# A change to a kernel

A Trainium2 kernel in Tile for eight cores. Each change is traced through the code before it is run; then its result is given, and at the end why.

## The inputs

From the reference program:

~~~python
kernel_name = 'mk_xattn_seq_d2_seqx_r2_835238'
~~~

The reference program's inputs, by name, type and shape, before any split over the cores:

~~~text
x: bfloat16 [2, 2048, 512]
ctx_1024: bfloat16 [2, 77, 512]
L0_xattn_sa_wq: bfloat16 [512, 512]
L0_xattn_sa_wk: bfloat16 [512, 512]
L0_xattn_sa_wv: bfloat16 [512, 512]
L0_xattn_sa_wo: bfloat16 [512, 512]
L0_xattn_ca_wq: bfloat16 [512, 512]
L0_xattn_ca_wk: bfloat16 [512, 512]
L0_xattn_ca_wv: bfloat16 [512, 512]
L0_xattn_ca_wo: bfloat16 [512, 512]
L0_xattn_g_sa: bfloat16 [512]
L0_xattn_b_sa: bfloat16 [512]
L0_xattn_g_qca: bfloat16 [512]
L0_xattn_b_qca: bfloat16 [512]
L0_xattn_g_kca: bfloat16 [512]
L0_xattn_b_kca: bfloat16 [512]
L0_xattn_g_vca: bfloat16 [512]
L0_xattn_b_vca: bfloat16 [512]
L0_xattn_g_out: bfloat16 [512]
L0_xattn_b_out: bfloat16 [512]
L0_xattn_ffn_w1: bfloat16 [2048, 512]
L0_xattn_ffn_b1: bfloat16 [2048]
L0_xattn_ffn_w2: bfloat16 [512, 2048]
L0_xattn_ffn_b2: bfloat16 [512]
L1_xattn_W_qkv: bfloat16 [1536, 512]
L1_xattn_b_qkv: bfloat16 [1536]
L1_xattn_W_o: bfloat16 [512, 512]
L1_xattn_b_o: bfloat16 [512]
L1_xattn_ln_gamma: bfloat16 [512]
L1_xattn_ln_beta: bfloat16 [512]
~~~

## The kernel

This version passes the check below. Parts that the changes do not touch are left out, as marked.

~~~python
import math
import concourse.bass as bass
import concourse.tile as tile
from concourse import mybir
from concourse.masks import make_identity
BF = mybir.dt.bfloat16
F32 = mybir.dt.float32
HF = mybir.dt.float16
I32 = mybir.dt.int32
ACTF = mybir.ActivationFunctionType
ALU = mybir.AluOpType
ENG = mybir.EngineType
ALL = ("core_a", "core_b", "hbm")
SCALE = 1.0 / math.sqrt(32.0)
SHIFT_SA = 60.0
SHIFT_CA = 45.0
SHIFT_L1 = 0.0
EPS = 1e-5
NK = 77
R_MIN = math.exp(-75.0)
R_MAX = math.exp(62.0)
def input_shard_spec():
    d = {"x": (None, ALL, None)}
    for n in ("sa_wo", "ca_wq", "ca_wk", "ca_wv", "ca_wo", "ffn_w1", "ffn_w2"):
        d["L0_xattn_" + n] = (ALL, None)
    d["L1_xattn_W_o"] = (ALL, None)
    return d
def kernel(tc, ins, outs):
# ... lines 29 to 33 left out
    with ExitStack() as es:
        cst = es.enter_context(tc.tile_pool(name="cst", bufs=1))
        pst_stack = ExitStack()
        pst = pst_stack.enter_context(tc.tile_pool(name="pst", bufs=8, space=bass.MemoryType.PSUM))
        _n = [0]
        def C(shape, dt, name):
            return cst.tile(shape, dt, name=name)
        def S(shape, dt, name):
            return stp.tile(shape, dt, name=name)
        def bank():
            _n[0] += 1
            return pst.tile([128, 512], F32, name=f"bk{_n[0]}", tag="bk")
        def slot():
            _n[0] += 1
            return ps.tile([128, 1024], F32, name=f"sc{_n[0]}", tag="sc")
        def tlslot():
            _n[0] += 1
            return ptl.tile([128, 512], F32, name=f"tl{_n[0]}", tag="tl")
        def accslot():
            _n[0] += 1
            return pacc.tile([128, 512], F32, name=f"acc{_n[0]}", tag="acc")
        w_names = ["so", "cq", "co", "lq", "lo"]
        W = {n: C([128, 4, 512], HF, "W" + n) for n in w_names}
        W1 = C([128, 4, 2048], HF, "W1")
        W2 = C([128, 16, 512], HF, "W2")
        KV = [C([128, 8, 520], HF, f"KV{h}") for h in range(4)]
        KD = [nc.dram_tensor(f"kvd{h}", [128, 8, 520], HF) for h in range(4)]
        KCD = [nc.dram_tensor(f"kcd{l}", [8, 64, 2 * NK], HF) for l in range(2)]
        vca = [C([NK, 8, 2, 2, 33], HF, f"vca{l}") for l in range(2)]
        KE = [nc.dram_tensor(f"kve{h}", [128, 8, 520], HF) for h in range(4)]
        YF = [nc.dram_tensor(f"yf{i}", [8, 128, 512], BF) for i in range(4)]
        FL = C([1, 8, 64], F32, "FL")
        YD = [nc.dram_tensor(f"yd{i}", [8, 128, 512], BF) for i in range(3)]
        YS = [C([128, 8, 256], BF, f"YS{i}") for i in range(2)]
# ... lines 68 to 71 left out
        NS = 26
# ... lines 73 to 75 left out
        sem_i = [0]
        def allgather(pairs):
            s = cc.sems[sem_i[0]]
            sem_i[0] += 1
            tot = 0
            for dst, src, pat in pairs:
                tot += cc.remote_dma_broadcast_einops(dst, src, remote_sem=s, repeat=pat)
            cc.wait_inc(s, tot, acquire=[d for d, _, _ in pairs])
        stp2 = es.enter_context(tc.tile_pool(name="stp2", bufs=1))
        st_stack = ExitStack()
        stp = st_stack.enter_context(tc.tile_pool(name="stp", bufs=1))
        es.enter_context(tc.manual_schedule())
        def P2(shape, dt, name):
            return stp2.tile(shape, dt, name=name)
        q0 = C([128, 4, 512], HF, "q0")
        xt = S([128, 4, 512], BF, "xt")
        x = ins["x"]
        def load_x(b):
            nc.sync.dma_start(
                out=xt[:, 2 * b : 2 * b + 2, :], in_=x[b, :, :].rearrange("(t p) d -> p t d", p=128)
            )
        raw = {n: S([128, 4, 512], BF, "raw" + n) for n in ("sk", "sv", "sq")}
        def load_raw(n):
            nc.sync.dma_start(out=raw[n][:], in_=L0("sa_w" + n[1])[:, :].rearrange("(j p) d -> p j d", p=128))
# ... lines 100 to 109 left out
        ident = C([128, 128], BF, "ident")
        make_identity(nc, ident[:])
        identh = C([128, 128], HF, "identh")
# ... lines 113 to 115 left out
        KVs = [stp2.tile([128, 4, 520], HF, name=f"KVs{b}", tag=f"KVs{b}") for b in range(2)]
# ... lines 117 to 122 left out
        def bcast(pool, n, src, parts=128):
            t = pool.tile([parts, 512], BF, name="bc" + n)
            nc.sync.dma_start(out=t[:], in_=src.partition_broadcast(parts))
            return t
        def rstd(dst, var):
            nc.gpsimd.tensor_scalar(out=dst, in0=var, scalar1=EPS, scalar2=None, op0=ALU.add)
            nc.gpsimd.tensor_tensor(out=dst, in0=dst, in1=mhalf[0 : dst.shape[0], 0 : dst.shape[1]], op=ALU.pow)
        def psbf(t, n, dt=BF):
            return t[:].bitcast(dt)[:, 0:n]
        pwarm = bank()
        for i in range(10):
            nc.tensor.matmul(pwarm[:], lhsT=q0[:, 0, 0:128], rhs=zero, start=True, stop=True)
        gbsa = stp2.tile([128, 2, 512], BF, name="gbsa", tag="gz")
        for i, n in enumerate(("g_sa", "b_sa")):
            nc.sync.dma_start(out=gbsa[:, i, :], in_=L0(n)[:].partition_broadcast(128))
        ctx = P2([NK, 2, 512], BF, "ctx")
        nc.sync.dma_start(out=ctx[:], in_=ins["ctx_1024"].rearrange("b p d -> p b d"))
        off = 8
        PC = {}
# ... lines 142 to 150 left out
        nprow2 = off
        stk = {}
        PAIRS = [("ck", "cv"), ("so", "cq"), ("co", "lo"), ("lk", "lv"), ("lq", None)]
        LOFF = {"lq": 0, "lk": 512, "lv": 1024}
        pid = nc.sync.partition_id()
        for pr in PAIRS:
# ... lines 157 to 180 left out
        QT = C([128, 2, 4, 256], HF, "QT")
        Wt = {n: S([128, 4, 512], HF, "Wt" + n) for n in ("sk", "sv", "sq")}
        pcol1 = S([128, 8], F32, "pcol1")
        def trans_w(n):
            for g in range(2):
                p = bank()
                pv = psbf(p, 1024).rearrange("p (c o) -> p c o", c=2)
                for c in range(2):
                    for j in range(4):
                        nc.tensor.transpose(
                            pv[:, c, j * 128 : (j + 1) * 128],
                            raw[n][:, j, (2 * g + c) * 128 : (2 * g + c + 1) * 128], ident[:],
                        )
                evac("act" if g == 0 else "dve", Wt[n][:, 2 * g : 2 * g + 2, :], pv)
        def evac(eng, o, i):
            if eng == "act":
                nc.scalar.copy(out=o, in_=i)
            else:
                nc.vector.tensor_copy(out=o, in_=i)
        def ln_rows(b):
            st = stp.tile([128, 2, 6], F32, name=f"st{b}", tag="st", bufs=2)
            mv = stp.tile([128, 2, 2], F32, name=f"mv{b}", tag="mv", bufs=2)
            rs = stp.tile([128, 2], F32, name=f"rs{b}", tag="rs", bufs=2)
            z = stp.tile([128, 2, 512], HF, name=f"z{b}", tag="z0", bufs=2)
            for t in range(2):
                nc.vector.bn_stats(out=st[:, t, :], in_=xt[:, 2 * b + t, :])
                nc.vector.bn_aggr(out=mv[:, t, :], in_=st[:, t, :])
            rstd(rs[:], mv[:, :, 1])
            for t in range(2):
                nc.vector.tensor_scalar(
                    out=z[:, t, :], in0=xt[:, 2 * b + t, :], scalar1=mv[:, t, 0:1], scalar2=rs[:, t : t + 1],
                    op0=ALU.subtract, op1=ALU.mult,
                )
            return z
        def make_q0(b, z):
            for t in range(2):
                nc.vector.tensor_tensor(out=q0[:, 2 * b + t, :], in0=z[:, t, :], in1=gbsa[:, 0, :], op=ALU.mult)
                nc.vector.tensor_tensor(out=q0[:, 2 * b + t, :], in0=q0[:, 2 * b + t, :], in1=gbsa[:, 1, :], op=ALU.add)
        def trans_x(b, z):
            xn = stp.tile([128, 4, 256], HF, name=f"xn{b}", tag="xn", bufs=2)
            for g in range(2):
                p = bank()
                pv = psbf(p, 512, HF).rearrange("p (c r) -> p c r", c=2)
                for t in range(2):
                    for cc_ in range(2):
                        c = 2 * g + cc_
                        nc.tensor.transpose(
                            pv[:, cc_, t * 128 : (t + 1) * 128], z[:, t, c * 128 : (c + 1) * 128], identh[:]
                        )
                for cc_ in range(2):
                    c = 2 * g + cc_
                    if g == 0:
                        nc.scalar.activation(
                            out=xn[:, c, :], in_=pv[:, cc_, :], func=ACTF.Identity,
                            bias=pcol1[:, 4 + c : 5 + c], scale=pcol1[:, c : c + 1],
                        )
                    else:
                        nc.vector.tensor_scalar(
                            out=xn[:, c, :], in0=pv[:, cc_, :], scalar1=pcol1[:, c : c + 1],
                            scalar2=pcol1[:, 4 + c : 5 + c], op0=ALU.mult, op1=ALU.add,
                        )
            return xn
        def proj_t(w, xn, dst):
            for g in range(2):
                pk = bank()
                for hh in range(2):
                    hg = 2 * g + hh
                    for c in range(4):
                        nc.tensor.matmul(
                            pk[:, hh * 256 : (hh + 1) * 256], lhsT=Wt[w][:, c, hg * 128 : (hg + 1) * 128],
                            rhs=xn[:, c, :], start=(c == 0), stop=(c == 3),
                        )
                evac("act" if g == 0 else "dve", dst[:, 2 * g : 2 * g + 2, 0:256],
                     pk[:].rearrange("p (h k) -> p h k", h=2))
        def proj_v(b, xn):
            for t in range(2):
                pvv = bank()
                for c in range(4):
                    nc.tensor.matmul(
                        pvv[:], lhsT=xn[:, c, t * 128 : (t + 1) * 128], rhs=Wt["sv"][:, c, :],
                        start=(c == 0), stop=(c == 3),
                    )
                o = KVs[b][:, :, 256 + t * 132 : 256 + (t + 1) * 132].rearrange("p h (e d) -> p h e d", d=33)[:, :, :, 0:32]
                evac("act" if t == 0 else "dve", o, pvv[:].rearrange("p (h e d) -> p h e d", h=4, e=4))
        p = bank()
        nc.tensor.transpose(psbf(p, 8), prow1[0:8, :], ident[0:8, 0:8])
        nc.scalar.copy(out=pcol1[:], in_=psbf(p, 8))
        z_0 = ln_rows(0)
        trans_w("sk")
        xn_0 = trans_x(0, z_0)
        trans_w("sv")
        proj_t("sk", xn_0, KVs[0])
        proj_v(0, xn_0)
        for hg in range(4):
            allgather([(KV[hg][:], KVs[0][:, hg, :], "R p f -> S p R f")])
        z_1 = ln_rows(1)
        trans_w("sq")
        proj_t("sq", xn_0, QT[:, 0, :, :])
        xn_1 = trans_x(1, z_1)
        proj_t("sk", xn_1, KVs[1])
        proj_v(1, xn_1)
        proj_t("sq", xn_1, QT[:, 1, :, :])
        make_q0(0, z_0)
        make_q0(1, z_1)
        st_stack.close()
        pst_stack.close()
        ps = es.enter_context(tc.tile_pool(name="ps", bufs=3, space=bass.MemoryType.PSUM, reuse_waits="tile"))
        pacc = es.enter_context(tc.tile_pool(name="pacc", bufs=1, space=bass.MemoryType.PSUM, reuse_waits="tile"))
        ptl = es.enter_context(tc.tile_pool(name="ptl", bufs=1, space=bass.MemoryType.PSUM, reuse_waits="tile"))
        wk = es.enter_context(tc.tile_pool(name="at", bufs=1, reuse_waits="tile"))
        pcol = C([128, 64], F32, "pcol")
        kcT = [C([128, 4, 2, NK], HF, f"kcT{l}") for l in range(2)]
        zc_ = stp2.tile([128, 2, 512], HF, name="zc", tag="gz")
        zc = zc_[0:NK, :, :]
        zkT = P2([128, 4, 2, NK], HF, "zkT")
        zvT = P2([128, 4, 2, NK], HF, "zvT")
        cT = P2([128, 4, 2, NK], HF, "cT")
        W12s = stp2.tile([128, 4, 520], HF, name="W12s", tag="KVs0")
        W12v = W12s[:].rearrange("p a b -> p (a b)")
        W1s = W12v[:, 0:1024].rearrange("p (c o) -> p c o", c=4)
        W2s = W12v[:, 1024:2048].rearrange("p (c o) -> p c o", c=16)
        def col(n, i):
            o = PC[n][0] + i
            return pcol[:, o : o + 1]
# ... lines 305 to 308 left out
        SEM = 0.2
        def mm(o, lhsT, rhs, **kw):
            n = 1
            for d in rhs.shape[1:]:
                n *= d
            M.pe += max(n, 48) * lhsT.shape[0] / 128 / 1950
            nc.tensor.matmul(o, lhsT=lhsT, rhs=rhs, **kw)
        def tp(o, i, idt):
            M.pe += i.shape[1] / 1950
            nc.tensor.transpose(o, i, idt)
        def dve(dur, after=None):
            M.dve = max(M.dve, (M.pe if after is None else after) + SEM) + dur
            return M.dve
        bk = {"tl": [False, 0.0], 0: [False, 0.0], 1: [False, 0.0], 2: [False, 0.0]}
        slot_n = [0]
        endp = [False]
        def getp():
            kind = yield "ps"
            bk[kind][0] = True
            if kind == "tl":
                return tlslot(), kind
            slot_n[0] += 1
            return slot(), kind
        def rel(kind, at=None):
            bk[kind][0] = False
            bk[kind][1] = (M.dve if at is None else at) + SEM
        kvw = {}
        def prep_kv(l):
            w = kvw[l]
            src_k, src_v = (zkT, zvT) if l == 0 else (cT, cT)
            kl = P2([64, 2, NK], HF, f"kl{l}")
            vl = P2([NK, 2, 2, 33], HF, f"vl{l}")
            ks = P2([64, 2, 1], F32, f"ks{l}")
            nc.gpsimd.memset(vl[:, :, :, 32:33], 1.0)
            p, ph = yield from getp()
            pv = p[0:64, 0 : 2 * NK].rearrange("p (b k) -> p b k", b=2)
            for c in range(4):
                mm(pv, w[:, c, 0:64], src_k[:, c, :, :], start=(c == 0), stop=(c == 3))
            nc.vector.reduce_sum(ks[:, :, 0], pv, axis=mybir.AxisListType.X)
            nc.vector.tensor_scalar(out=ks[:], in0=ks[:], scalar1=-1.0 / NK, scalar2=None, op0=ALU.mult)
            nc.vector.tensor_tensor(out=kl[:], in0=pv, in1=ks[:].to_broadcast([64, 2, NK]), op=ALU.add)
            rel(ph, dve(1.2))
            allgather([(KCD[l][:, :, :], kl[:].rearrange("p b k -> p (b k)"), "R p f -> S R p f")])
            nc.sync.dma_start(
                out=kcT[l][:].rearrange("p h b k -> p h (b k)"),
                in_=KCD[l][:, :, :].rearrange("(h two) p f -> (two p) h f", two=2),
            )
            yield None
            p, ph = yield from getp()
            for b in range(2):
                for c in range(4):
                    mm(
                        p[0:NK, b * 64 : (b + 1) * 64], src_v[:, c, b, :], w[:, c, 64:128],
                        start=(c == 0), stop=(c == 3),
                    )
            pvv = p[0:NK, 0:128].rearrange("p (b h d) -> p b h d", b=2, d=32)
            if l == 0:
                nc.vector.tensor_copy(out=vl[:, :, :, 0:32], in_=pvv)
            else:
                for b in range(2):
                    nc.vector.tensor_tensor(
                        out=vl[:, b, :, 0:32], in0=pvv[:, b], in1=bbv[:].rearrange("p (h d) -> p h d", d=32), op=ALU.add
                    )
            rel(ph, dve(0.5))
            allgather([
                (vca[l][:].rearrange("p r b h d -> p r (b h d)"), vl[:].rearrange("p b h d -> p (b h d)"), "R p f -> S p R f")
            ])
            yield None
        def prep():
            p, ph = yield from getp()
            tp(psbf(p, nprow2), prow2[0:nprow2, :], ident[0:nprow2, 0:nprow2])
            nc.vector.tensor_copy(out=pcol[:, 0:nprow2], in_=psbf(p, nprow2))
            stc = P2([NK, 2, 6], F32, "stc")
            mvc = P2([NK, 2, 2], F32, "mvc")
            rsc = P2([NK, 2], F32, "rsc")
            for b in range(2):
                nc.vector.bn_stats(out=stc[:, b, :], in_=ctx[:, b, :])
                nc.vector.bn_aggr(out=mvc[:, b, :], in_=stc[:, b, :])
            rstd(rsc[:], mvc[:, :, 1])
            for b in range(2):
                nc.vector.tensor_scalar(
                    out=zc[:, b, :], in0=ctx[:, b, :], scalar1=mvc[:, b, 0:1], scalar2=rsc[:, b : b + 1],
                    op0=ALU.subtract, op1=ALU.mult,
                )
            rel(ph, dve(4.0))
            yield None
            def prep_pair(pr):
                t = stk[pr]
                p, ph = yield from getp()
                n = 128 if pr[1] else 64
                pv = psbf(p, 512).rearrange("p (c o) -> p c o", c=4)[:, :, 0:n]
                for c in range(4):
                    tp(pv[:, c, :], t[0:n, c * 128 : (c + 1) * 128], ident[0:n, 0:n])
                s = P2([128, 4, n], HF, "snd" + pr[0])
                nc.vector.tensor_copy(out=s[:], in_=pv)
                rel(ph, dve(0.6))
                if pr[0] in ("ck", "lk"):
                    kvw[0 if pr[0] == "ck" else 1] = s
                    return
                allgather([
                    (W[m][:].rearrange("p c (r o) -> p c r o", r=8), s[:, :, 64 * i : 64 * i + 64], "R p c o -> S p c R o")
                    for i, m in enumerate(pr) if m
                ])
            yield from prep_pair(PAIRS[0])
            for src, which in ((zc, 0), (ctx, 1)):
                p, ph = yield from getp()
                pv = psbf(p, 640, HF if which == 0 else BF).rearrange("p (c b k) -> p c b k", c=4, b=2)
                for b in range(2):
                    for c in range(4):
                        tp(
                            pv[:, c, b, 0:NK], src[:, b, c * 128 : (c + 1) * 128], (identh if which == 0 else ident)[0:NK, 0:NK]
                        )
                yield None
                if which == 0:
                    for c in range(4):
                        for dst, g, bb in ((zkT, "g_kca", "b_kca"), (zvT, "g_vca", "b_vca")):
                            nc.vector.tensor_scalar(
                                out=dst[:, c, :, :], in0=pv[:, c, :, 0:NK], scalar1=col(g, c), scalar2=col(bb, c),
                                op0=ALU.mult, op1=ALU.add,
                            )
                        dve(0.5)
                else:
                    for b in range(2):
                        nc.vector.tensor_copy(out=cT[:, :, b, :], in_=pv[:, :, b, 0:NK])
                    dve(0.8)
                rel(ph)
                yield None
            yield from prep_kv(0)
            yield from prep_pair(PAIRS[1])
            yield from prep_pair(PAIRS[2])
            p, ph = yield from getp()
            pv = psbf(p, 1024).rearrange("p (c o) -> p c o", c=4)
            for c in range(4):
                for t in range(2):
                    tp(pv[:, c, t * 128 : (t + 1) * 128], w1l[:, t, c * 128 : (c + 1) * 128], ident[:])
            nc.vector.tensor_copy(out=W1s, in_=pv)
            w1v = W1[:].rearrange("p c (r o) -> p c r o", r=8)
            allgather([(w1v[:, c : c + 2], W1s[:, c : c + 2, :], "R p c o -> S p c R o") for c in (0, 2)])
            rel(ph, dve(1.1))
            yield None
            p, ph = yield from getp()
            pv = psbf(p, 1024).rearrange("p (c o) -> p c o", c=16)
            for c in range(16):
                tp(pv[:, c, :], w2l[:, c * 128 : (c + 1) * 128], ident[0:64, 0:64])
            nc.vector.tensor_copy(out=W2s, in_=pv)
            w2v = W2[:].rearrange("p c (r o) -> p c r o", r=8)
            allgather([(w2v[:, i : i + 8], W2s[:, i : i + 8, :], "R p c o -> S p c R o") for i in (0, 8)])
            rel(ph, dve(1.1))
            yield None
            for pr in PAIRS[3:]:
                yield from prep_pair(pr)
            allgather([(KD[hg][:, :, :], KVs[1][:, hg, :], "R p f -> S p R f") for hg in range(4)])
            yield from prep_kv(1)
        r_all = C([128, 4, 48], F32, "r_all")
        On = [C([128, 512], HF, f"On{i}") for i in range(4)]
        def slots_free():
            x, y_ = bk[slot_n[0] % 3], bk[(slot_n[0] + 1) % 3]
            return 1e9 if x[0] or y_[0] else max(x[1], y_[1])
        def exp_time():
            k = slot_n[0] % 3
            slot_n[0] += 1
            M.act = max(M.act, M.pe + SEM) + 0.91
            bk[k][1] = M.act + SEM
            return M.act + SEM
        def emit_scores(qb, hg, j):
# ... lines 474 to 485 left out
        def emit_exp(sl):
            pts = []
            for s in sl:
                _n[0] += 1
                pt = wk.tile([128, 1024], BF, name=f"pt{_n[0]}", tag="pt", bufs=4)
                nc.scalar.activation(out=pt[:], in_=s[:], func=ACTF.Exp, bias=-SHIFT_SA, scale=SCALE)
                pts.append(pt)
            return pts
        def norm(dst, acc, nh, r):
            v = acc[:, 0 : nh * 33].rearrange("p (h d) -> p h d", d=33)
            nc.vector.reciprocal(out=r, in_=v[:, :, 32])
            nc.vector.tensor_tensor(
                out=dst.rearrange("p (h d) -> p h d", d=32), in0=v[:, :, 0:32],
                in1=r.unsqueeze(2).to_broadcast([128, nh, 32]), op=ALU.mult,
            )
        def tail_bufs(par):
            mk = lambda shape, dt, n: wk.tile(shape, dt, name=f"t{par}{n}")
            if par == 0:
                r = [mk([128, 512], F32, f"r{i}")[:] for i in range(2)]
                f = mk([128, 16, 128], HF, "f")[:]
            else:
                kv1 = stp2.tile([128, 1040], F32, name="t1r", tag="KVs1")
                r = [kv1[:, 0:512], kv1[:, 512:1024]]
                f = stp2.tile([128, 2080], HF, name="t1f", tag="KVs0")[:, 0:2048].rearrange("p (a b) -> p a b", a=16)
            return {
                "dT": [mk([128, 4, 128], HF, f"dT{i}")[:] for i in range(2)],
                "z": [mk([128, 512], HF, f"z{i}")[:] for i in range(2)],
                "r": r, "q1": [mk([128, 512], HF, "q1")[:]], "q2b": [mk([128, 512], F32, "q2b")[:]],
                "qT": [mk([128, 4, 128], HF, "qT")[:]], "f": [f],
                "x1": [mk([128, 512], HF, "x1")[:]], "oc": [mk([128, 512], HF, "oc")[:]],
                "ptc": [mk([NK, 1024], BF, f"ptc{i}")[:] for i in range(2)], "y": [mk([128, 512], BF, "y")[:]],
            }
        nfin = [0]
        ones = C([128, 64], F32, "ones")
        nc.vector.memset(ones[:], 1.0)
        flag = C([1, 1], I32, "flag")
        def flags():
            t1 = wk.tile([128, 192], F32, name="chk1")
            t2 = wk.tile([128, 1], F32, name="chk2")
# ... lines 525 to 535 left out
        def flag_value():
            f1 = wk.tile([1, 1], F32, name="flmax")
            nc.vector.tensor_reduce(
                out=f1[:], in_=FL[:].rearrange("p r f -> p (r f)"), axis=mybir.AxisListType.X, op=ALU.max
            )
            nc.vector.tensor_copy(out=flag[:], in_=f1[:])
            return nc.values_load(flag[0:1, 0:1], min_val=0, max_val=128)
        def slow_path():
            for qb in (2, 3, 0, 1):
                b, t = divmod(qb, 2)
                if qb == 0:
                    for hg in range(4):
                        nc.sync.dma_start(out=KV[hg][:], in_=KE[hg][:, :, :])
                for hg in range(4):
                    acc = accslot()
                    for h in range(4):
                        hs = slice(32 * h, 32 * h + 32)
                        sl = [slot(), slot()]
                        for i in range(4):
                            nc.tensor.matmul(
                                sl[i // 2][:, (i % 2) * 512 : (i % 2 + 1) * 512],
                                lhsT=QT[hs, b, hg, t * 128 : (t + 1) * 128], rhs=KV[hg][hs, 2 * i : 2 * i + 2, 0:256],
                                start=True, stop=True,
                            )
                        m = wk.tile([128, 2], F32, name=f"sm{qb}{hg}{h}", tag="sm", bufs=2)
                        nm = wk.tile([128, 1], F32, name=f"snm{qb}{hg}{h}", tag="snm", bufs=2)
                        for i in range(2):
                            nc.vector.reduce_max(m[:, i : i + 1], sl[i][:], axis=mybir.AxisListType.X)
                        nc.vector.reduce_max(nm[:], m[:], axis=mybir.AxisListType.X)
                        nc.vector.tensor_scalar(out=nm[:], in0=nm[:], scalar1=-SCALE, scalar2=None, op0=ALU.mult)
                        for i in range(2):
                            pq = wk.tile([128, 1024], BF, name=f"pq{qb}{hg}{h}{i}", tag="pt", bufs=4)
                            nc.scalar.activation(out=pq[:], in_=sl[i][:], func=ACTF.Exp, bias=nm[:, 0:1], scale=SCALE)
                            pT = wk.tile([128, 1024], BF, name=f"pT{qb}{hg}{h}{i}", tag="pt", bufs=4)
                            pp = tlslot()
                            for k in range(8):
                                nc.tensor.transpose(
                                    psbf(pp, 1024)[:, k * 128 : (k + 1) * 128], pq[:, k * 128 : (k + 1) * 128], ident[:]
                                )
                            nc.vector.tensor_copy(out=pT[:], in_=psbf(pp, 1024))
                            for k in range(8):
                                R, half = 4 * i + k // 2, k % 2
                                nc.tensor.matmul(
                                    acc[:, h * 33 : (h + 1) * 33], lhsT=pT[:, k * 128 : (k + 1) * 128],
                                    rhs=KV[hg][:, R, 256 + half * 132 + h * 33 : 256 + half * 132 + (h + 1) * 33],
                                    start=(h == 0 and i == 0 and k == 0), stop=(i == 1 and k == 7), skip_group_check=True,
                                )
                    rr = wk.tile([128, 4], F32, name=f"srr{qb}{hg}", tag="srr", bufs=2)
                    norm(On[qb][:, hg * 128 : (hg + 1) * 128], acc, 4, rr[:])
                endp[0] = False
                g, w = tail(qb, False, True), None
                try:
                    while True:
                        w = g.send("tl" if w == "ps" else None)
                except StopIteration:
                    pass
        tb = {}
        par_ = [0]
        def tail(qb, last, slow=False):
            b = qb // 2
            par = 0 if slow else qb % 2
            if par not in tb:
                tb[par] = tail_bufs(par)
            B = tb[par]
            rot = {}
            class V:
                def __init__(self, ap):
                    self.ap = ap
                def __getitem__(self, k):
                    return self.ap[k] if k != slice(None) else self.ap
            def T(shape, dt, name, bufs=1):
                rot[name] = rot.get(name, -1) + 1
                return V(B[name][rot[name] % len(B[name])])
            def Ts(shape, dt, name, bufs=2):
                _n[0] += 1
                return wk.tile(shape, dt, name=f"{name}_{_n[0]}", tag=f"{name}{par}", bufs=bufs)
            def transposes(src, affine=None):
                d = T([128, 4, 128], HF, "dT", 2)
                multi = endp[0]
                for g in range(2 if multi else 1):
                    cs = range(2 * g, 2 * g + 2) if multi else range(4)
                    p, ph = yield from getp()
                    pv = psbf(p, 512, HF).rearrange("p (c q) -> p c q", c=4)
                    for c in cs:
                        tp(pv[:, c, :], src[:, c * 128 : (c + 1) * 128], identh[:])
                    act = multi and g == 1
                    for c in cs if affine else cs[0:1]:
                        if affine is None:
                            evac("act" if act else "dve", d[:, cs[0] : cs[-1] + 1, :], pv[:, cs[0] : cs[-1] + 1, :])
                        elif act:
                            nc.scalar.activation(
                                out=d[:, c, :], in_=pv[:, c, :], func=ACTF.Identity,
                                scale=col(affine[0], c), bias=col(affine[1], c),
                            )
                        else:
                            nc.vector.tensor_scalar(
                                out=d[:, c, :], in0=pv[:, c, :], scalar1=col(affine[0], c), scalar2=col(affine[1], c),
                                op0=ALU.mult, op1=ALU.add,
                            )
                    if act:
                        M.act = max(M.act, M.pe + SEM) + 0.5
                        rel(ph, M.act)
                    else:
                        rel(ph, dve((0.35 if affine is None else 1.05) / (2 if multi else 1)))
                yield (max(M.dve, M.act) if multi else M.dve) + SEM
                return d
            def stats(r):
                st = Ts([128, 6], F32, "tst", 2)
                mv = Ts([128, 2], F32, "tmv", 2)
                rs = Ts([128, 1], F32, "trs", 2)
                nc.vector.bn_stats(out=st[:], in_=r)
                nc.vector.bn_aggr(out=mv[:], in_=st[:])
                rstd(rs[:], mv[:, 1:2])
                M.pool = max(M.pool, dve(0.85) + SEM) + 0.95
                return mv, rs
            def normalize(r, mv, rs):
                z = T([128, 512], HF, "z", 2)
                nc.vector.tensor_scalar(
                    out=z[:], in0=r, scalar1=mv[:, 0:1], scalar2=rs[:, 0:1], op0=ALU.subtract, op1=ALU.mult
                )
                dve(0.46, M.pool)
                return z
            def proj_out(oT, w, resid):
                p, ph = yield from getp()
                for c in range(4):
                    mm(p[:, 0:512], oT[:, c, :], w[:, c, :], start=(c == 0), stop=(c == 3))
                    if c < 3:
                        yield None
                r = T([128, 512], F32, "r", 2)
                nc.vector.tensor_tensor(out=r[:], in0=p[:, 0:512], in1=resid, op=ALU.add)
                rel(ph, dve(0.6))
                return r
            def qproj(xT, w, bias):
                d = T([128, 4, 128], HF, "qT")
                multi = endp[0]
                for g in range(2 if multi else 1):
                    hs = range(2 * g, 2 * g + 2) if multi else range(4)
                    p, ph = yield from getp()
                    pv = p[:, 0:512].rearrange("p (h q) -> p h q", h=4)
                    for hg in hs:
                        for c in range(4):
                            mm(
                                pv[:, hg, :], w[:, c, hg * 128 : (hg + 1) * 128], xT[:, c, :],
                                start=(c == 0), stop=(c == 3),
                            )
                        if hg < hs[-1]:
                            yield None
                    sl_ = slice(hs[0], hs[-1] + 1)
                    act = multi and g == 1 and bias is None
                    if bias is None:
                        evac("act" if act else "dve", d[:, sl_, :], pv[:, sl_, :])
                    else:
                        o = PC[bias][0]
                        nc.vector.tensor_tensor(
                            out=d[:, sl_, :], in0=pv[:, sl_, :],
                            in1=pcol[:, o + hs[0] : o + hs[-1] + 1].unsqueeze(2).to_broadcast([128, len(hs), 128]), op=ALU.add,
                        )
                    if act:
                        M.act = max(M.act, M.pe + SEM) + 0.3
                        rel(ph, M.act)
                    else:
                        rel(ph, dve(0.33 if multi else 0.6))
                yield (max(M.dve, M.act) if multi else M.dve) + SEM
                return d
            def cattn(l, qT, roff, shift):
                yield "slots"
                sl = [slot(), slot()]
                for hg in range(4):
                    for r in range(4):
                        mm(
                            sl[r // 2][0:NK, (r % 2) * 512 + hg * 128 : (r % 2) * 512 + (hg + 1) * 128],
                            kcT[l][32 * r : 32 * r + 32, hg, b, :], qT[32 * r : 32 * r + 32, hg, :],
                            start=True, stop=True,
                        )
                pts = []
                for s in sl:
                    pt = T([NK, 1024], BF, "ptc", 2)
                    nc.scalar.activation(out=pt[:], in_=s[0:NK, :], func=ACTF.Exp, bias=-shift, scale=SCALE)
                    pts.append(pt)
                tr = [exp_time() for _ in sl]
                yield tr[0]
                o = T([128, 512], HF, "oc")
                ov = o[:].rearrange("p (g r d) -> p g r d", g=4, r=4)
                for g in range(2):
                    p, ph = yield from getp()
                    for i in range(8):
                        hg, r = i // 2, 2 * g + i % 2
                        mm(
                            p[:, i * 33 : (i + 1) * 33],
                            pts[g][:, (r % 2) * 512 + hg * 128 : (r % 2) * 512 + (hg + 1) * 128],
                            vca[l][:, (4 * hg + r) // 2, b, r % 2, :], start=(i == 0), stop=True, skip_group_check=True,
                        )
                    v = p[:, 0:264].rearrange("p (h d) -> p h d", d=33)
                    r_ = r_all[:, qb, roff + g * 8 : roff + g * 8 + 8]
                    nc.vector.reciprocal(out=r_, in_=v[:, :, 32])
                    nc.vector.tensor_tensor(
                        out=ov[:, :, 2 * g : 2 * g + 2, :],
                        in0=p[:, 0:264].rearrange("p (h r d) -> p h r d", r=2, d=33)[:, :, :, 0:32],
                        in1=r_.rearrange("p (h r) -> p h r", r=2).unsqueeze(3).to_broadcast([128, 4, 2, 32]), op=ALU.mult,
                    )
                    rel(ph, dve(0.6))
                    yield max(M.dve + SEM, tr[1])
                return o
            def cattn_max(l, qT, roff, shift):
# ... lines 740 to 742 left out
                for g in range(2):
# ... lines 744 to 754 left out
                    pb = wk.tile([128, 1024], BF, name=f"pb{l}{g}{qb}", tag="pt", bufs=4)
# ... lines 756 to 832 left out
            for m in range(16):
                mm(p[:, 0:512], f[:, m, :], W2[:, m, :], start=(m == 0), stop=(m == 15))
                if m < 15:
                    yield None
            x1 = T([128, 512], HF, "x1")
            nc.vector.tensor_tensor(out=x1[:], in0=p[:, 0:512], in1=q2b[:], op=ALU.add)
            rel(ph, dve(0.6))
            x1b = T([128, 512], F32, "q2b")
            nc.gpsimd.tensor_tensor(out=x1b[:], in0=x1[:], in1=bbo[:], op=ALU.add)
            yield M.dve + SEM
            xT = yield from transposes(x1)
            qT = yield from qproj(xT, W["lq"], "bq")
            o = yield from cattn(1, qT, 32, SHIFT_L1)
            nfin[0] += 1
            if nfin[0] == 4:
# ... lines 848 to 867 left out
            else:
                for i in range(2):
                    h_ = slice(256 * i, 256 * i + 256)
                    allgather([(YS[i][:], y[:, h_], "R p f -> S p R f")])
                for i in range(2):
                    h_ = slice(256 * i, 256 * i + 256)
                    (nc.sync if i == 0 else nc.scalar).dma_start(out=ov[:, :, h_], in_=YS[i][:])
        quads = [(qb, hg, j) for qb in range(4) for hg in range(4) for j in range(4)]
        tails = [(prep(), None)]
        gens = []
        NACT = 2
        accs = {}
        pend = []
        fillable = [False]
        nexp = [0]
        def fill(until):
            while fillable[0] and M.pe + 0.14 < until:
                mm(accs[0][:, 256:512], zt[:, 0:128], zt[:], start=False, stop=True, skip_group_check=True)
            M.pe = max(M.pe, until)
        def ready(g, i):
            w = g[1]
            if w is None:
                return 0.0
            if w == "slots":
                return slots_free()
            if w == "ps":
                return min(bank_free())[0]
            if isinstance(w, tuple):
                return 0.0 if i >= w[1] else 1e9
            return w
        def bank_free():
            ks = ["tl"] + ([slot_n[0] % 3] if endp[0] else [])
            return [(1e9 if bk[k][0] else bk[k][1], n, k) for n, k in enumerate(ks)]
        def tails_ready(i):
            while tails and len(gens) < NACT and all(tails[0][1] != g[2] for g in gens):
                t_ = tails.pop(0)
                gens.append([t_[0], None, t_[1]])
            return [(ready(g, i), g) for g in gens]
        def tail_step(g):
            try:
                g[1] = g[0].send(min(bank_free())[2] if g[1] == "ps" else None)
            except StopIteration:
                gens.remove(g)
        def pv_piece():
            (qb, hg, j), pts, hh, hl, _, qi = pend.pop(0)
# ... lines 913 to 916 left out
            for k in range(4):
                R, half = 2 * j + k // 2, k % 2
                mm(
                    acc[:, h * 33 : (h + 1) * 33],
                    pts[hh][:, hl * 512 + k * 128 : hl * 512 + (k + 1) * 128],
                    KV[hg][:, R, 256 + half * 132 + h * 33 : 256 + half * 132 + (h + 1) * 33],
                    start=(j == 0 and k == 0 and h == 0), stop=(j == 3 and k == 3), skip_group_check=True,
                )
            fillable[0] = not (j == 3 and h == 3)
            if j == 3 and h == 3:
                norm(On[qb][:, hg * 128 : (hg + 1) * 128], acc, 4, r_all[:, qb, hg * 4 : hg * 4 + 4])
                dve(0.45)
                if hg == 3:
                    tails.append((tail(qb, qb == 3), qb % 2))
                if qb == 0:
                    nc.sync.dma_start(out=KE[hg][:, :, :], in_=KV[hg][:])
                if qb == 1:
                    nc.sync.dma_start(out=KV[hg][:], in_=KD[hg][:, :, :])
        i = 0
        while i < len(quads) or pend:
            endp[0] = i == len(quads)
            tr = tails_ready(i)
            sf = slots_free()
            ok = i < len(quads) and not (pend and pend[0][5] <= i - 2)
# ... lines 941 to 958 left out
            else:
                c = [r_ for r_, g in tr]
                if ok:
                    c.append(sf)
                if pend:
                    c.append(pend[0][4])
                fill(min(c))
        fillable[0] = False
        endp[0] = True
        while True:
            tr = tails_ready(1000)
            if not tr:
                break
            r_, g = min(tr, key=lambda v: max(v[0], M.pe))
            M.pe = max(M.pe, r_)
            tail_step(g)
        v = flag_value()
        with tc.If(v > 0):
            slow_path()
~~~

## The check

Each version is built for the chip and then run in the instruction-level simulator with its race detector on. The run must end, and the outputs must be finite and agree with the reference within bounds. A version can fail by a data race, a semaphore race, a deadlock, NaN or inf, wrong values, a read of memory that it has not written, or a refusal by the build. The simulator fills memory that was never written with NaN and refuses most reads of bytes that still belong to an earlier tile. Tile gives a tile its slot at its first write; tiles of one tag take their slots in the order in which the code first writes them, while other ready work may be reordered; a deadlock over slots is found when the kernel is built.

## Change 1, to the kernel above

~~~diff
--- before.py
+++ after.py
@@ -82,8 +82,7 @@
                 tot += cc.remote_dma_broadcast_einops(dst, src, remote_sem=s, repeat=pat)
             cc.wait_inc(s, tot, acquire=[d for d, _, _ in pairs])
         stp2 = es.enter_context(tc.tile_pool(name="stp2", bufs=1))
-        st_stack = ExitStack()
-        stp = st_stack.enter_context(tc.tile_pool(name="stp", bufs=1))
+        stp = es.enter_context(tc.tile_pool(name="stp", bufs=1))
         es.enter_context(tc.manual_schedule())
         def P2(shape, dt, name):
             return stp2.tile(shape, dt, name=name)
@@ -273,24 +272,20 @@
         proj_v(0, xn_0)
         for hg in range(4):
             allgather([(KV[hg][:], KVs[0][:, hg, :], "R p f -> S p R f")])
-        z_1 = ln_rows(1)
         trans_w("sq")
         proj_t("sq", xn_0, QT[:, 0, :, :])
+        z_1 = ln_rows(1)
         xn_1 = trans_x(1, z_1)
         proj_t("sk", xn_1, KVs[1])
         proj_v(1, xn_1)
-        proj_t("sq", xn_1, QT[:, 1, :, :])
-        make_q0(0, z_0)
-        make_q0(1, z_1)
-        st_stack.close()
         pst_stack.close()
         ps = es.enter_context(tc.tile_pool(name="ps", bufs=3, space=bass.MemoryType.PSUM, reuse_waits="tile"))
         pacc = es.enter_context(tc.tile_pool(name="pacc", bufs=1, space=bass.MemoryType.PSUM, reuse_waits="tile"))
         ptl = es.enter_context(tc.tile_pool(name="ptl", bufs=1, space=bass.MemoryType.PSUM, reuse_waits="tile"))
-        wk = es.enter_context(tc.tile_pool(name="at", bufs=1, reuse_waits="tile"))
+        wk = es.enter_context(tc.tile_pool(name="at", bufs=1))
         pcol = C([128, 64], F32, "pcol")
         kcT = [C([128, 4, 2, NK], HF, f"kcT{l}") for l in range(2)]
-        zc_ = stp2.tile([128, 2, 512], HF, name="zc", tag="gz")
+        zc_ = stp2.tile([128, 2, 512], HF, name="zc", tag="zc")
         zc = zc_[0:NK, :, :]
         zkT = P2([128, 4, 2, NK], HF, "zkT")
         zvT = P2([128, 4, 2, NK], HF, "zvT")
@@ -374,10 +369,24 @@
                 (vca[l][:].rearrange("p r b h d -> p r (b h d)"), vl[:].rearrange("p b h d -> p (b h d)"), "R p f -> S p R f")
             ])
             yield None
+        def prep_pair(pr):
+            t = stk[pr]
+            p, ph = yield from getp()
+            n = 128 if pr[1] else 64
+            pv = psbf(p, 512).rearrange("p (c o) -> p c o", c=4)[:, :, 0:n]
+            for c in range(4):
+                tp(pv[:, c, :], t[0:n, c * 128 : (c + 1) * 128], ident[0:n, 0:n])
+            s = P2([128, 4, n], HF, "snd" + pr[0])
+            nc.vector.tensor_copy(out=s[:], in_=pv)
+            rel(ph, dve(0.6))
+            if pr[0] in ("ck", "lk"):
+                kvw[0 if pr[0] == "ck" else 1] = s
+                return
+            allgather([
+                (W[m][:].rearrange("p c (r o) -> p c r o", r=8), s[:, :, 64 * i : 64 * i + 64], "R p c o -> S p c R o")
+                for i, m in enumerate(pr) if m
+            ])
         def prep():
-            p, ph = yield from getp()
-            tp(psbf(p, nprow2), prow2[0:nprow2, :], ident[0:nprow2, 0:nprow2])
-            nc.vector.tensor_copy(out=pcol[:, 0:nprow2], in_=psbf(p, nprow2))
             stc = P2([NK, 2, 6], F32, "stc")
             mvc = P2([NK, 2, 2], F32, "mvc")
             rsc = P2([NK, 2], F32, "rsc")
@@ -385,31 +394,20 @@
                 nc.vector.bn_stats(out=stc[:, b, :], in_=ctx[:, b, :])
                 nc.vector.bn_aggr(out=mvc[:, b, :], in_=stc[:, b, :])
             rstd(rsc[:], mvc[:, :, 1])
+            dve(1.6)
+            p, ph = yield from getp()
+            tp(psbf(p, nprow2), prow2[0:nprow2, :], ident[0:nprow2, 0:nprow2])
+            nc.vector.tensor_copy(out=pcol[:, 0:nprow2], in_=psbf(p, nprow2))
+            rel(ph, dve(0.2))
+            yield None
+            yield from prep_pair(PAIRS[1])
+            yield from prep_pair(PAIRS[2])
             for b in range(2):
                 nc.vector.tensor_scalar(
                     out=zc[:, b, :], in0=ctx[:, b, :], scalar1=mvc[:, b, 0:1], scalar2=rsc[:, b : b + 1],
                     op0=ALU.subtract, op1=ALU.mult,
                 )
-            rel(ph, dve(4.0))
-            yield None
-            def prep_pair(pr):
-                t = stk[pr]
-                p, ph = yield from getp()
-                n = 128 if pr[1] else 64
-                pv = psbf(p, 512).rearrange("p (c o) -> p c o", c=4)[:, :, 0:n]
-                for c in range(4):
-                    tp(pv[:, c, :], t[0:n, c * 128 : (c + 1) * 128], ident[0:n, 0:n])
-                s = P2([128, 4, n], HF, "snd" + pr[0])
-                nc.vector.tensor_copy(out=s[:], in_=pv)
-                rel(ph, dve(0.6))
-                if pr[0] in ("ck", "lk"):
-                    kvw[0 if pr[0] == "ck" else 1] = s
-                    return
-                allgather([
-                    (W[m][:].rearrange("p c (r o) -> p c r o", r=8), s[:, :, 64 * i : 64 * i + 64], "R p c o -> S p c R o")
-                    for i, m in enumerate(pr) if m
-                ])
-            yield from prep_pair(PAIRS[0])
+            dve(0.8)
             for src, which in ((zc, 0), (ctx, 1)):
                 p, ph = yield from getp()
                 pv = psbf(p, 640, HF if which == 0 else BF).rearrange("p (c b k) -> p c b k", c=4, b=2)
@@ -433,9 +431,8 @@
                     dve(0.8)
                 rel(ph)
                 yield None
+            yield from prep_pair(PAIRS[0])
             yield from prep_kv(0)
-            yield from prep_pair(PAIRS[1])
-            yield from prep_pair(PAIRS[2])
             p, ph = yield from getp()
             pv = psbf(p, 1024).rearrange("p (c o) -> p c o", c=4)
             for c in range(4):
@@ -455,10 +452,33 @@
             allgather([(w2v[:, i : i + 8], W2s[:, i : i + 8, :], "R p c o -> S p c R o") for i in (0, 8)])
             rel(ph, dve(1.1))
             yield None
-            for pr in PAIRS[3:]:
-                yield from prep_pair(pr)
             allgather([(KD[hg][:, :, :], KVs[1][:, hg, :], "R p f -> S p R f") for hg in range(4)])
+            make_q0(0, z_0)
+            make_q0(1, z_1)
+            dve(3.2)
+            tails.insert(0, (prep_b(), "b"))
+        pb_done = [False]
+        def prep_b():
+            yield from own_q()
+            yield from prep_pair(PAIRS[4])
+            yield from prep_pair(PAIRS[3])
             yield from prep_kv(1)
+            pb_done[0] = True
+        def own_q():
+            for g in range(2):
+                p, ph = yield from getp()
+                for hh in range(2):
+                    for c in range(4):
+                        mm(
+                            p[:, hh * 256 : (hh + 1) * 256], Wt["sq"][:, c, (2 * g + hh) * 128 : (2 * g + hh + 1) * 128],
+                            xn_1[:, c, :], start=(c == 0), stop=(c == 3),
+                        )
+                        if c == 1:
+                            yield None
+                    yield None
+                evac("dve", QT[:, 1, 2 * g : 2 * g + 2, :], p[:, 0:512].rearrange("p (h k) -> p h k", h=2))
+                rel(ph, dve(0.6))
+                yield None
         r_all = C([128, 4, 48], F32, "r_all")
         On = [C([128, 512], HF, f"On{i}") for i in range(4)]
         def slots_free():
@@ -499,21 +519,43 @@
                 in1=r.unsqueeze(2).to_broadcast([128, nh, 32]), op=ALU.mult,
             )
         def tail_bufs(par):
-            mk = lambda shape, dt, n: wk.tile(shape, dt, name=f"t{par}{n}")
+            def on(pool, tag, n, dt, bufs=1):
+                _n[0] += 1
+                return pool.tile([128, n], dt, name=f"tb{par}{tag}{_n[0]}", tag=tag, bufs=bufs)
+            def split(t, n):
+                w = t.shape[1] // n
+                return [t[:, i * w : (i + 1) * w] for i in range(n)]
             if par == 0:
-                r = [mk([128, 512], F32, f"r{i}")[:] for i in range(2)]
-                f = mk([128, 16, 128], HF, "f")[:]
+                f = on(stp, "rawsq", 2048, HF)[:]
+                r = split(on(stp, "rawsk", 1024, F32), 2)
+                ptc = split(on(stp, "rawsv", 2048, BF), 2)
+                dz = split(on(stp, "Wtsk", 2048, HF), 4)
+                ox = split(on(stp, "Wtsv", 2048, HF), 4)
+                q2b = on(stp, "xn", 512, F32, 2)[:]
+                y = wk.tile([128, 512], BF, name="ty0")[:]
+            elif par == 1:
+                f = on(stp2, "KVs0", 2080, HF)[:, 0:2048]
+                r = split(on(stp2, "KVs1", 1040, F32), 1)[0]
+                r = [r[:, 0:512], r[:, 512:1024]]
+                ptc = split(on(stp, "Wtsq", 2048, BF), 2)
+                dz = split(on(stp, "xt", 2048, HF), 4)
+                ox = split(on(stp, "z0", 1024, HF, 2), 2) + split(on(stp, "z0", 1024, HF, 2), 2)
+                q2b = on(stp, "xn", 512, F32, 2)[:]
+                y = wk.tile([128, 512], BF, name="ty1")[:]
             else:
-                kv1 = stp2.tile([128, 1040], F32, name="t1r", tag="KVs1")
-                r = [kv1[:, 0:512], kv1[:, 512:1024]]
-                f = stp2.tile([128, 2080], HF, name="t1f", tag="KVs0")[:, 0:2048].rearrange("p (a b) -> p a b", a=16)
+                v0, v1, v2 = [KV[i][:].rearrange("p r f -> p (r f)") for i in range(3)]
+                f = v0[:, 0:2048]
+                r = [v0[:, 2048 + 1024 * i : 3072 + 1024 * i].bitcast(F32) for i in range(2)]
+                ptc = [v1[:, 1024 * i : 1024 * i + 1024].bitcast(BF) for i in range(2)]
+                q2b = v1[:, 2048:3072].bitcast(F32)
+                dz = [v2[:, 512 * i : 512 * i + 512] for i in range(4)]
+                ox = [v2[:, 2048 + 512 * i : 2560 + 512 * i] for i in range(4)]
+                y = v1[:, 3072:3584].bitcast(BF)
+            q3 = lambda a_: a_.rearrange("p (h q) -> p h q", h=4)
             return {
-                "dT": [mk([128, 4, 128], HF, f"dT{i}")[:] for i in range(2)],
-                "z": [mk([128, 512], HF, f"z{i}")[:] for i in range(2)],
-                "r": r, "q1": [mk([128, 512], HF, "q1")[:]], "q2b": [mk([128, 512], F32, "q2b")[:]],
-                "qT": [mk([128, 4, 128], HF, "qT")[:]], "f": [f],
-                "x1": [mk([128, 512], HF, "x1")[:]], "oc": [mk([128, 512], HF, "oc")[:]],
-                "ptc": [mk([NK, 1024], BF, f"ptc{i}")[:] for i in range(2)], "y": [mk([128, 512], BF, "y")[:]],
+                "dT": [q3(dz[0]), q3(dz[1])], "z": dz[2:4], "r": r, "q1": [ox[0]], "q2b": [q2b], "qT": [q3(ox[1])],
+                "f": [f.rearrange("p (a b) -> p a b", a=16)], "x1": [ox[2]], "oc": [ox[3]],
+                "ptc": [t[0:NK, :] for t in ptc], "y": [y],
             }
         nfin = [0]
         ones = C([128, 64], F32, "ones")
@@ -543,9 +585,9 @@
         def slow_path():
             for qb in (2, 3, 0, 1):
                 b, t = divmod(qb, 2)
-                if qb == 0:
+                if t == 0:
                     for hg in range(4):
-                        nc.sync.dma_start(out=KV[hg][:], in_=KE[hg][:, :, :])
+                        nc.sync.dma_start(out=KV[hg][:], in_=(KD if b else KE)[hg][:, :, :])
                 for hg in range(4):
                     acc = accslot()
                     for h in range(4):
@@ -593,7 +635,7 @@
         par_ = [0]
         def tail(qb, last, slow=False):
             b = qb // 2
-            par = 0 if slow else qb % 2
+            par = 0 if slow else (0, 1, 0, 2)[qb]
             if par not in tb:
                 tb[par] = tail_bufs(par)
             B = tb[par]
@@ -840,6 +882,7 @@
             x1b = T([128, 512], F32, "q2b")
             nc.gpsimd.tensor_tensor(out=x1b[:], in0=x1[:], in1=bbo[:], op=ALU.add)
             yield M.dve + SEM
+            assert pb_done[0]
             xT = yield from transposes(x1)
             qT = yield from qproj(xT, W["lq"], "bq")
             o = yield from cattn(1, qT, 32, SHIFT_L1)
@@ -875,7 +918,7 @@
         quads = [(qb, hg, j) for qb in range(4) for hg in range(4) for j in range(4)]
         tails = [(prep(), None)]
         gens = []
-        NACT = 2
+        NACT = [2]
         accs = {}
         pend = []
         fillable = [False]
@@ -899,7 +942,9 @@
             ks = ["tl"] + ([slot_n[0] % 3] if endp[0] else [])
             return [(1e9 if bk[k][0] else bk[k][1], n, k) for n, k in enumerate(ks)]
         def tails_ready(i):
-            while tails and len(gens) < NACT and all(tails[0][1] != g[2] for g in gens):
+            if i == len(quads):
+                NACT[0] = 3
+            while tails and len(gens) < NACT[0] and all(g[2] is not None and tails[0][1] != g[2] for g in gens):
                 t_ = tails.pop(0)
                 gens.append([t_[0], None, t_[1]])
             return [(ready(g, i), g) for g in gens]
@@ -927,7 +972,7 @@
                 norm(On[qb][:, hg * 128 : (hg + 1) * 128], acc, 4, r_all[:, qb, hg * 4 : hg * 4 + 4])
                 dve(0.45)
                 if hg == 3:
-                    tails.append((tail(qb, qb == 3), qb % 2))
+                    tails.append((tail(qb, qb == 3), (0, 1, 0, 2)[qb]))
                 if qb == 0:
                     nc.sync.dma_start(out=KE[hg][:, :, :], in_=KV[hg][:])
                 if qb == 1:
@@ -965,13 +1010,16 @@
                 fill(min(c))
         fillable[0] = False
         endp[0] = True
+        NACT[0] = 3
         while True:
             tr = tails_ready(1000)
             if not tr:
                 break
-            r_, g = min(tr, key=lambda v: max(v[0], M.pe))
-            M.pe = max(M.pe, r_)
-            tail_step(g)
+            now = [g for r_, g in tr if r_ <= M.pe]
+            if now:
+                tail_step(now[-1])
+            else:
+                M.pe = min(r_ for r_, g in tr)
         v = flag_value()
         with tc.If(v > 0):
             slow_path()
~~~

### Trace

1. Hunks in order.
- `stp` now lives to the end: `st_stack` is gone.
- `ln_rows(1)` moves after `proj_t("sq", xn_0, ...)`. `proj_t("sq", xn_1, ...)`, both `make_q0` calls and `st_stack.close()` leave the prologue.
- `wk` loses `reuse_waits="tile"`; `zc` gets its own tag.
- `prep_pair` moves out of `prep`, and `prep` is reordered.
- `prep_b` and `own_q` are new.
- `tail_bufs` lays buffers on tags of `stp` and `stp2`, and on `KV[0..2]` for par 2.
- `slow_path` reloads `KV` at qb 2 and qb 0.
- Tail keys become (0, 1, 0, 2); `assert pb_done[0]`; `NACT` becomes a list; `tails_ready` and the final loop change.

2. Does `wk` now overlay `stp` without waits? The old `wk` opened after `st_stack.close()`. Now `stp` is still open, so it keeps its bytes. `pst_stack.close()` remains, and the PSUM pools that follow keep `reuse_waits`. The suspicion ends at `stp = es.enter_context(...)`.

3. Space. The old `wk` tail buffers were 15360 bytes per parity plus 8192 for par 0's `r` and `f`: 38912. The old region was shared with `stp`. `stp` holds `xt` 4096, three raw 12288, three `Wt` 12288, `z0` 2×2048 and `xn` 2×2048, so 36864 plus small tiles. `wk` keeps two `y` tiles, 2048, and `zc` adds 2048. That is 40960 against 38912, a growth near 2 KiB plus the small tiles. The full total cannot be formed because allocation lines are left out.

4. Sizes on the reused tags. `rawsk` 1024 F32 is 4096, `rawsq` and `rawsv` 2048×2 are 4096, `Wt*` 4096, `xt` 4096. `z0` 1024 HF is 2048, `xn` 512 F32 is 2048, `KVs0` 2080×2 and `KVs1` 1040×4 are both 4160. `split` gives 512 HF pieces from 2048 by 4, and 1024 BF pieces from 2048 by 2. No slot grows.

5. Can a tail take a slot whose old tile is still to be read? Par 0 takes `rawsq`, `rawsk`, `rawsv`, `Wtsk` and `Wtsv`. Their readers are `trans_w`, `proj_t("sk")` and `proj_v`, all in the prologue. `xn` has two slots: the third tile (tail 0's `q2b`) takes `xn_0`'s, last read by `proj_t("sq", xn_0, ...)`. Those readers come earlier in the code.

6. Par 1 takes `Wtsq` and the second `xn` slot, and `own_q` reads `Wt["sq"]` and `xn_1`. Could tail 1 write first? `prep` ends with `tails.insert(0, (prep_b(), "b"))`, so `prep_b` is started first, and tail 0 may join it. With `NACT[0]` at 2, tail 1 needs one of them to end. Tail 0 cannot end before `prep_b`: it meets `assert pb_done[0]` before its second attention. If the two-gen limit grows to 3 at `i == len(quads)`, quads of qb 2 and 3 have already needed `QT[:, 1]`. So tail 1 follows `own_q`.

7. `z0` and `xt` for par 1: `make_q0(0, z_0)` and `make_q0(1, z_1)` are in `prep`, before any tail starts because of `g[2] is not None`. `gbsa` is also read there; its tag `gz` no longer passes to `zc`, so the moved read still finds its bytes. `xt` is last read in `ln_rows(1)`.

8. `KVs0` order: `KVs[0]`, `W12s`, then tail 1's `f`. `W12s` is read by allgathers in `prep`. `KVs1`: `KVs[1]` is read by the `KD` allgather in `prep`, before tail 1. Ordered.

9. Is q0 ready for tail 0? It is written at the end of `prep`, and tails wait for `prep` to leave `gens`. `W["so"]`, `W["cq"]`, `W["co"]`, `W["lo"]`, `W1` and `W2` are gathered in `prep`; `lq` and the layer 1 keys are gathered in `prep_b`, which the assertion guards. `prep_kv(0)` follows `prep_pair(PAIRS[0])`, which sets `kvw[0]`; `PAIRS[3]` precedes `prep_kv(1)`. The number of allgathers is unchanged, so `sems` indices stay inside `NS`.

10. `QT[:, 1]` is first read by the scores of qb 2, at i = 32; `emit_scores` is left out. The writer is `own_q`, the first work of `prep_b`. `prep` starts at i = 0 and is shorter than before, with the layer 1 work removed. The `KD` gather must likewise precede i near 20, and it now comes earlier in the generator. The generators are scheduled by a model whose selecting lines are left out; the margin looks wide but is not provable here.

11. `own_q` PSUM: `hh` = 0 uses columns 0..255, `hh` = 1 columns 256..511 of one 2 KiB bank. Each group finishes c = 3 before the next `start`. The Trainium skill's PSUM page says a start clears bits, not data, so the finished half stays. Yields occur inside a group, but `bk[kind][0]` is held until `rel`, so no other matmul enters the bank. Evacuation is a VectorE copy to HF in SBUF, which is legal.

12. Par 2 on `KV`: 8×520 = 4160 elements. `v0` uses 0..2047, 2048..3071 and 3072..4095; `v1` reaches 3583; `v2` reaches 4095. All are inside, with 4-byte aligned starts for the F32 views. Tail 3 is appended only at the last `pv_piece` of qb 3, after every `KV` read has been written in code; Tile tracks the overlap through the same tile. `KV` no longer receives remote data then: later halves come by local DMA from `KD`.

13. Does the slow path read clobbered `KV`? Order is (2, 3, 0, 1): at qb 2, `t == 0` and b = 1 load `KD`; at qb 0 they load `KE`. qb 3 and qb 1 reuse these. The slow tail uses par 0, which does not touch `KV`. Closed by `(KD if b else KE)`.

14. Tail 2 and tail 0 share par 0, but equal keys forbid both in `gens`. Tail 3 has key 2. Three concurrent tails at the end: can the loop stall? A generator holding a bank yields None, which is ready at once; others wait by `bank_free`. `slots_free` returns 1e9 only if one of the next two is held, and its holder is then runnable. `M.pe = min(...)` thus gets a finite time. The `NACT[0]` rise at `i == len(quads)` is harmless.

15. Completion order of tails may change; `nfin` counts attentions, so the flag step follows all `r_all` writes from tails. Output lines are partly left out, and no fault is visible in the printed part.

16. Could `assert pb_done[0]` fire? Tail 0 must pass two output projections, four transposes, the full FFN and a 16-step `W2` loop; `prep_b` has about six short pieces and starts no later. Unlikely.

17. Forecast: no fault follows from the printed lines. The riskiest access is tail 1 taking `Wtsq` and `xn_1`'s slot, closed by `assert pb_done[0]` together with `len(gens) < NACT[0]`. Remaining doubt lies in the space total and the omitted scheduling lines. A pass is expected.

Verdict before the run: it passes the check (chance of passing: 77 in 100).

### Result

The version passed the check.

## Why change 1 passed

A near version deadlocked:

~~~text
concourse.bass_interp.DeadlockException: Deadlock detected!
Tile zc_399 (needed by I-541, InstTensorScalarPtr from kernel.py::403) is waiting for a slot of tag 'gz' of pool 'stp2' (bufs=1); all of that tag's slots are held by gbsa_167.
If the tiles on a line above must be live at the same time, raise bufs= for their tag or give some of them another tag.
Core 0, ins I-542, InstTensorScalarPtr from kernel.py::403 deadlocked waiting for instruction I-541, InstTensorScalarPtr from kernel.py::403 to start in instruction I-542
Core 0, ins I-587, InstMatmult from kernel.py::310 deadlocked waiting for instruction I-541, InstTensorScalarPtr from kernel.py::403 to complete in instruction I-587
[cut]
~~~

From that version to this one (the hunks that bear on the fault; 5 others are left out):

~~~diff
--- before.py
+++ after.py
@@ -283,5 +286,5 @@
         pcol = C([128, 64], F32, "pcol")
         kcT = [C([128, 4, 2, NK], HF, f"kcT{l}") for l in range(2)]
-        zc_ = stp2.tile([128, 2, 512], HF, name="zc", tag="gz")
+        zc_ = stp2.tile([128, 2, 512], HF, name="zc", tag="zc")
         zc = zc_[0:NK, :, :]
         zkT = P2([128, 4, 2, NK], HF, "zkT")
@@ -450,59 +453,31 @@
             rel(ph, dve(1.1))
             yield None
-            yield from own_1()
-            yield from prep_pair(PAIRS[4])
-            yield from prep_pair(PAIRS[3])
-            yield from prep_kv(1)
             allgather([(KD[hg][:, :, :], KVs[1][:, hg, :], "R p f -> S p R f") for hg in range(4)])
             make_q0(0, z_0)
             make_q0(1, z_1)
             dve(3.2)
-        def own_1():
-            xn = stp.tile([128, 4, 256], HF, name="xn1", tag="xn", bufs=2)
+            tails.insert(0, (prep_b(), "b"))
+        pb_done = [False]
+        def prep_b():
+            yield from own_q()
+            yield from prep_pair(PAIRS[4])
+            yield from prep_pair(PAIRS[3])
+            yield from prep_kv(1)
+            pb_done[0] = True
+        def own_q():
             for g in range(2):
                 p, ph = yield from getp()
-                pv = psbf(p, 512, HF).rearrange("p (c r) -> p c r", c=2)
-                for t in range(2):
-                    for cc_ in range(2):
-                        c = 2 * g + cc_
-                        tp(pv[:, cc_, t * 128 : (t + 1) * 128], z_1[:, t, c * 128 : (c + 1) * 128], identh[:])
-                for cc_ in range(2):
-                    c = 2 * g + cc_
-                    nc.vector.tensor_scalar(
-                        out=xn[:, c, :], in0=pv[:, cc_, :], scalar1=pcol1[:, c : c + 1],
-                        scalar2=pcol1[:, 4 + c : 5 + c], op0=ALU.mult, op1=ALU.add,
-                    )
-                rel(ph, dve(0.75))
-                yield None
-            yield M.dve + SEM
-            def kq(w, dst):
-                for g in range(2):
-                    p, ph = yield from getp()
-                    for hh in range(2):
-                        for c in range(4):
-                            mm(
-                                p[:, hh * 256 : (hh + 1) * 256], Wt[w][:, c, (2 * g + hh) * 128 : (2 * g + hh + 1) * 128],
-                                xn[:, c, :], start=(c == 0), stop=(c == 3),
-                            )
-                            if c == 1:
-                                yield None
-                        yield None
-                    evac("dve", dst[:, 2 * g : 2 * g + 2, 0:256], p[:, 0:512].rearrange("p (h k) -> p h k", h=2))
-                    rel(ph, dve(0.6))
+                for hh in range(2):
+                    for c in range(4):
+                        mm(
+                            p[:, hh * 256 : (hh + 1) * 256], Wt["sq"][:, c, (2 * g + hh) * 128 : (2 * g + hh + 1) * 128],
+                            xn_1[:, c, :], start=(c == 0), stop=(c == 3),
+                        )
+                        if c == 1:
+                            yield None
                     yield None
-            yield from kq("sk", KVs[1])
-            for t in range(2):
-                p, ph = yield from getp()
-                for c in range(4):
-                    mm(
-                        p[:, 0:512], xn[:, c, t * 128 : (t + 1) * 128], Wt["sv"][:, c, :],
-                        start=(c == 0), stop=(c == 3),
-                    )
-                    yield None
-                o = KVs[1][:, :, 256 + t * 132 : 256 + (t + 1) * 132].rearrange("p h (e d) -> p h e d", d=33)[:, :, :, 0:32]
-                evac("dve", o, p[:, 0:512].rearrange("p (h e d) -> p h e d", h=4, e=4))
+                evac("dve", QT[:, 1, 2 * g : 2 * g + 2, :], p[:, 0:512].rearrange("p (h k) -> p h k", h=2))
                 rel(ph, dve(0.6))
                 yield None
-            yield from kq("sq", QT[:, 1, :, :])
         r_all = C([128, 4, 48], F32, "r_all")
         On = [C([128, 512], HF, f"On{i}") for i in range(4)]
~~~

The change moves `make_q0(0, z_0)` and `make_q0(1, z_1)` from the prologue to the end of `prep`. They are the printed readers of `gbsa`, whose tag `gz` has one slot.

In the kernel before the change, `zc` shared that tag safely, because both calls preceded its first write. After the move, `prep` writes `zc` with `nc.vector.tensor_scalar` well before it reaches `make_q0`. The line that keeps this right is `tag="zc"`.

The near version has the late `make_q0` calls and still `tag="gz"`. Its message names the cycle's visible end: `zc_399`, needed by I-541, waits for a `gz` slot held by `gbsa_167`. I-542 and I-587 then wait on I-541. The message does not name the reads that keep `gbsa` alive. In the printed code they are the `make_q0` multiply and add, which stand later on the same Vector engine. The deciding rule comes from the message: the first write of a tile waits while all slots of its tag are held.

The other reused tags are safe in the printed code. `g[2] is not None` keeps tails out until `prep` ends, and `prep_b`, inserted first, runs `own_q` before tail 1 takes `Wtsq`.

On a chip. No chip run of this version is shown, and a pass in the simulator leaves that open.

The trace in hindsight. Step 7 decided the case: "its tag `gz` no longer passes to `zc`". It described the danger as lost bytes; the near run shows a slot wait instead. Step 17 then ranked tail 1's use of `Wtsq` as riskiest, while the only failure on record sits on `gz`. The totals of step 3 recount correctly: 38912, 36864 and 40960. The pass settles its open space total, the timing of `own_q` and the `KD` gather in step 10, and `assert pb_done[0]` in step 16, for the schedule built. Step 10 rested on the left-out `emit_scores` and selecting lines, steps 14 to 16 partly on left-out tail lines.

To carry over. When reads of a tile are moved later in a kernel, check every tile that shares its one-slot tag: if, under `tc.manual_schedule()`, the next tile of that tag is now written before the moved reads on the same engine, it needs a tag or slot of its own, or its first write has to move behind those reads.
